# Moving the feed-forward blocks and the reload of their weights within the software-pipelined attention loop

A Trainium2 kernel in Tile, reviewed for correctness before it was run.

## The reference

~~~python
import numpy as np
import jax
import jax.numpy as jnp
def _softmax(x, axis=-1):
    return jax.nn.softmax(x, axis=axis)
def _gelu(x):
    return jax.nn.gelu(x, approximate=True)
def _silu(x):
    return jax.nn.silu(x)
def _sigmoid(x):
    return jax.nn.sigmoid(x)
def _layernorm(x, axis=-1, eps=1e-05):
    m = jnp.mean(x, axis=axis, keepdims=True)
    v = jnp.var(x, axis=axis, keepdims=True)
    return (x - m) / jnp.sqrt(v + eps)
def _scatter_add(tgt, idx, src, axis=0):
    return tgt.at[idx].add(src)
def _segment_sum(src, seg, n):
    return jax.ops.segment_sum(src, seg, n)
kernel_name = 'mk_seq_preln_d1_jaxref_r8_7dd5a8'
def setup_inputs(seed: int=0):
    np.random.seed(seed)
    _w = jnp.asarray
    def _L0_attn_setup():
        import jax, jax.numpy as jnp
        import numpy as np
        LN_EPS = 1e-05
        key = jax.random.key(seed)
        ks = jax.random.split(key, 4)
        B_, S, D = (32, 128, 128)
        return {'x': jax.random.normal(ks[0], (B_, S, D), dtype=jnp.float32), 'A': jax.random.normal(ks[1], (D, D), dtype=jnp.float32) * 0.01, 'B': jax.random.normal(ks[2], (D, D), dtype=jnp.float32) * 0.01, 'C': jax.random.normal(ks[3], (D, D), dtype=jnp.float32) * 0.01, 'gamma': jnp.ones((D,), dtype=jnp.float32), 'beta': jnp.zeros((D,), dtype=jnp.float32)}
    _L0_attn_in = _L0_attn_setup()
    def _L0_ffn_setup():
        import jax, jax.numpy as jnp
        import numpy as np
        DIM = 128
        DEPTH = 6
        HEADS = 16
        DIM_HEAD = 64
        WINDOW = 32
        INNER = HEADS * DIM_HEAD
        DIM_INNER = int(DIM * 4 * 2 / 3)
        QK_SCALE = 8.0
        def shift_tokens(t):
            a, s = jnp.split(t, 2, -1)
            s = jnp.pad(s, ((0, 0), (1, 0), (0, 0)))[:, :-1]
            return jnp.concatenate([a, s], -1)
        def l2norm(t):
            return t / jnp.maximum(jnp.linalg.norm(t, axis=-1, keepdims=True), 1e-12)
        def rotate_half(x):
            x1, x2 = jnp.split(x, 2, -1)
            return jnp.concatenate([-x2, x1], -1)
        def rotary_tables(n):
            half = jnp.arange(0, DIM_HEAD, 2, dtype=jnp.float32)
            inv_freq = 1.0 / 10000.0 ** (half / DIM_HEAD)
            t = jnp.arange(n, dtype=jnp.float32)
            freqs = t[:, None] * inv_freq[None, :]
            freqs = jnp.concatenate([freqs, freqs], -1)
            base_scale = (half + 0.4 * DIM_HEAD) / (1.4 * DIM_HEAD)
            power = (t - n // 2) / (WINDOW // 2)
            scale = base_scale[None, :] ** power[:, None]
            scale = jnp.concatenate([scale, scale], -1)
            return (freqs, scale)
        def local_attention(q, k, v):
            b, h, n, d = q.shape
            w = WINDOW
            nw = n // w
            bq = q.reshape(b, h, nw, w, d)
            bk = k.reshape(b, h, nw, w, d)
            bv = v.reshape(b, h, nw, w, d)
            def look(t):
                p = jnp.pad(t, ((0, 0), (0, 0), (1, 0), (0, 0), (0, 0)))
                return jnp.concatenate([p[:, :, :nw], p[:, :, 1:]], axis=3)
            bk2, bv2 = (look(bk), look(bv))
            seq = jnp.arange(n).reshape(nw, w)
            seq_p = jnp.pad(seq, ((1, 0), (0, 0)), constant_values=-1)
            jt = jnp.concatenate([seq_p[:nw], seq_p[1:]], axis=1)
            it = seq[:, :, None]
            jb = jt[:, None, :]
            mask = (it < jb) | (it > jb + w) | (jb == -1)
            sim = jnp.einsum('bhwie,bhwje->bhwij', bq, bk2) * QK_SCALE
            sim = jnp.where(mask, -jnp.finfo(sim.dtype).max, sim)
            attn = jax.nn.softmax(sim, -1)
            out = jnp.einsum('bhwij,bhwje->bhwie', attn, bv2)
            return out.reshape(b, h, n, d)
        def attn_layer(x, Wqkv, qs, ksc, Wo):
            b, n, _ = x.shape
            qkv = x @ Wqkv
            q, k, v = jnp.split(qkv, 3, -1)
            sh = lambda t: t.reshape(b, n, HEADS, DIM_HEAD).transpose(0, 2, 1, 3)
            q, k, v = (sh(q), sh(k), sh(v))
            q = l2norm(q) * qs
            k = l2norm(k) * ksc
            freqs, scale = rotary_tables(n)
            cos, sin = (jnp.cos(freqs), jnp.sin(freqs))
            q = q * cos * scale + rotate_half(q) * sin * scale
            inv = 1.0 / scale
            k = k * cos * inv + rotate_half(k) * sin * inv
            out = local_attention(q, k, v)
            out = out.transpose(0, 2, 1, 3).reshape(b, n, INNER)
            return out @ Wo
        def ffn_layer(x, g, bln, W1, b1, W2, b2):
            mu = x.mean(-1, keepdims=True)
            var = ((x - mu) ** 2).mean(-1, keepdims=True)
            xn = (x - mu) / jnp.sqrt(var + 1e-05) * g + bln
            hg = xn @ W1 + b1
            a, gate = jnp.split(hg, 2, -1)
            return a * jax.nn.gelu(gate, approximate=False) @ W2 + b2
        key = jax.random.key(seed)
        ks = jax.random.split(key, 8)
        B, N = (2, 256)
        init = lambda k, shape: jax.random.normal(k, shape, jnp.float32) * 0.02
        return {'x': jax.random.normal(ks[0], (B, N, DIM), jnp.float32), 'Wqkv': init(ks[1], (DEPTH, DIM, 3 * INNER)), 'q_scale': jnp.ones((DEPTH, DIM_HEAD), jnp.float32), 'k_scale': jnp.ones((DEPTH, DIM_HEAD), jnp.float32), 'Wo': init(ks[2], (DEPTH, INNER, DIM)), 'ln_g': jnp.ones((DEPTH, DIM), jnp.float32), 'ln_b': jnp.zeros((DEPTH, DIM), jnp.float32), 'W1': init(ks[3], (DEPTH, DIM, 2 * DIM_INNER)), 'b1': jnp.zeros((DEPTH, 2 * DIM_INNER), jnp.float32), 'W2': init(ks[4], (DEPTH, DIM_INNER, DIM)), 'b2': jnp.zeros((DEPTH, DIM), jnp.float32)}
    _L0_ffn_in = _L0_ffn_setup()
    _d = {'L0_attn_x': _L0_attn_in['x'], 'L0_attn_A': _L0_attn_in['A'], 'L0_attn_B': _L0_attn_in['B'], 'L0_attn_C': _L0_attn_in['C'], 'L0_attn_gamma': _L0_attn_in['gamma'], 'L0_attn_beta': _L0_attn_in['beta'], 'L0_ffn_Wqkv': _L0_ffn_in['Wqkv'], 'L0_ffn_q_scale': _L0_ffn_in['q_scale'], 'L0_ffn_k_scale': _L0_ffn_in['k_scale'], 'L0_ffn_Wo': _L0_ffn_in['Wo'], 'L0_ffn_ln_g': _L0_ffn_in['ln_g'], 'L0_ffn_ln_b': _L0_ffn_in['ln_b'], 'L0_ffn_W1': _L0_ffn_in['W1'], 'L0_ffn_b1': _L0_ffn_in['b1'], 'L0_ffn_W2': _L0_ffn_in['W2'], 'L0_ffn_b2': _L0_ffn_in['b2']}
    _x0 = _d['L0_attn_x']
    _d['L0_attn_x'] = jax.random.normal(jax.random.fold_in(jax.random.key(seed), 1), (8, 512, 128), dtype=_x0.dtype)
    del _x0
    return _d
def reference(L0_attn_x, L0_attn_A, L0_attn_B, L0_attn_C, L0_attn_gamma, L0_attn_beta, L0_ffn_Wqkv, L0_ffn_q_scale, L0_ffn_k_scale, L0_ffn_Wo, L0_ffn_ln_g, L0_ffn_ln_b, L0_ffn_W1, L0_ffn_b1, L0_ffn_W2, L0_ffn_b2):
    def _L0_attn_ref(x, A, B, C, gamma, beta):
        import jax, jax.numpy as jnp
        import numpy as np
        LN_EPS = 1e-05
        batch, seq_len, d = x.shape
        xb = jnp.einsum('bsd,ed->sbe', x, B)
        def step(h, xb_t):
            h = jnp.tanh(h @ A.T + xb_t)
            y = h @ C.T
            return (h, y)
        h0 = jnp.zeros((batch, d), dtype=x.dtype)
        _, ys = jax.lax.scan(step, h0, xb)
        out = jnp.transpose(ys, (1, 0, 2)) + x
        mu = jnp.mean(out, axis=-1, keepdims=True)
        var = jnp.mean(jnp.square(out - mu), axis=-1, keepdims=True)
        return (out - mu) * jax.lax.rsqrt(var + LN_EPS) * gamma + beta
    def _L0_ffn_ref(x, Wqkv, q_scale, k_scale, Wo, ln_g, ln_b, W1, b1, W2, b2):
        import jax, jax.numpy as jnp
        import numpy as np
        DIM = 128
        DEPTH = 6
        HEADS = 16
        DIM_HEAD = 64
        WINDOW = 32
        INNER = HEADS * DIM_HEAD
        DIM_INNER = int(DIM * 4 * 2 / 3)
        QK_SCALE = 8.0
        def shift_tokens(t):
            a, s = jnp.split(t, 2, -1)
            s = jnp.pad(s, ((0, 0), (1, 0), (0, 0)))[:, :-1]
            return jnp.concatenate([a, s], -1)
        def l2norm(t):
            return t / jnp.maximum(jnp.linalg.norm(t, axis=-1, keepdims=True), 1e-12)
        def rotate_half(x):
            x1, x2 = jnp.split(x, 2, -1)
            return jnp.concatenate([-x2, x1], -1)
        def rotary_tables(n):
            half = jnp.arange(0, DIM_HEAD, 2, dtype=jnp.float32)
            inv_freq = 1.0 / 10000.0 ** (half / DIM_HEAD)
            t = jnp.arange(n, dtype=jnp.float32)
            freqs = t[:, None] * inv_freq[None, :]
            freqs = jnp.concatenate([freqs, freqs], -1)
            base_scale = (half + 0.4 * DIM_HEAD) / (1.4 * DIM_HEAD)
            power = (t - n // 2) / (WINDOW // 2)
            scale = base_scale[None, :] ** power[:, None]
            scale = jnp.concatenate([scale, scale], -1)
            return (freqs, scale)
        def local_attention(q, k, v):
            b, h, n, d = q.shape
            w = WINDOW
            nw = n // w
            bq = q.reshape(b, h, nw, w, d)
            bk = k.reshape(b, h, nw, w, d)
            bv = v.reshape(b, h, nw, w, d)
            def look(t):
                p = jnp.pad(t, ((0, 0), (0, 0), (1, 0), (0, 0), (0, 0)))
                return jnp.concatenate([p[:, :, :nw], p[:, :, 1:]], axis=3)
            bk2, bv2 = (look(bk), look(bv))
            seq = jnp.arange(n).reshape(nw, w)
            seq_p = jnp.pad(seq, ((1, 0), (0, 0)), constant_values=-1)
            jt = jnp.concatenate([seq_p[:nw], seq_p[1:]], axis=1)
            it = seq[:, :, None]
            jb = jt[:, None, :]
            mask = (it < jb) | (it > jb + w) | (jb == -1)
            sim = jnp.einsum('bhwie,bhwje->bhwij', bq, bk2) * QK_SCALE
            sim = jnp.where(mask, -jnp.finfo(sim.dtype).max, sim)
            attn = jax.nn.softmax(sim, -1)
            out = jnp.einsum('bhwij,bhwje->bhwie', attn, bv2)
            return out.reshape(b, h, n, d)
        def attn_layer(x, Wqkv, qs, ksc, Wo):
            b, n, _ = x.shape
            qkv = x @ Wqkv
            q, k, v = jnp.split(qkv, 3, -1)
            sh = lambda t: t.reshape(b, n, HEADS, DIM_HEAD).transpose(0, 2, 1, 3)
            q, k, v = (sh(q), sh(k), sh(v))
            q = l2norm(q) * qs
            k = l2norm(k) * ksc
            freqs, scale = rotary_tables(n)
            cos, sin = (jnp.cos(freqs), jnp.sin(freqs))
            q = q * cos * scale + rotate_half(q) * sin * scale
            inv = 1.0 / scale
            k = k * cos * inv + rotate_half(k) * sin * inv
            out = local_attention(q, k, v)
            out = out.transpose(0, 2, 1, 3).reshape(b, n, INNER)
            return out @ Wo
        def ffn_layer(x, g, bln, W1, b1, W2, b2):
            mu = x.mean(-1, keepdims=True)
            var = ((x - mu) ** 2).mean(-1, keepdims=True)
            xn = (x - mu) / jnp.sqrt(var + 1e-05) * g + bln
            hg = xn @ W1 + b1
            a, gate = jnp.split(hg, 2, -1)
            return a * jax.nn.gelu(gate, approximate=False) @ W2 + b2
        for i in range(DEPTH):
            x = attn_layer(shift_tokens(x), Wqkv[i], q_scale[i], k_scale[i], Wo[i]) + x
            x = ffn_layer(shift_tokens(x), ln_g[i], ln_b[i], W1[i], b1[i], W2[i], b2[i]) + x
        return x
    x = L0_attn_x
    x = x + _L0_attn_ref(_layernorm(x, axis=-1), L0_attn_A, L0_attn_B, L0_attn_C, L0_attn_gamma, L0_attn_beta)
    x = x + _L0_ffn_ref(_layernorm(x, axis=-1), L0_ffn_Wqkv, L0_ffn_q_scale, L0_ffn_k_scale, L0_ffn_Wo, L0_ffn_ln_g, L0_ffn_ln_b, L0_ffn_W1, L0_ffn_b1, L0_ffn_W2, L0_ffn_b2)
    return x
_drawn_inputs = setup_inputs
def setup_inputs(seed=0):
    import zlib
    import numpy as np
    out = dict(_drawn_inputs(seed))
    spreads = {'L0_attn_gamma': (1.0, 0.2),
     'L0_attn_beta': (0.0, 0.1),
     'L0_ffn_q_scale': (1.0, 0.6),
     'L0_ffn_k_scale': (1.0, 0.6),
     'L0_ffn_ln_g': (1.0, 0.6),
     'L0_ffn_ln_b': (0.0, 0.8),
     'L0_ffn_b1': (0.0, 0.8),
     'L0_ffn_b2': (0.0, 0.304)}
    factors = {'L0_attn_A': 8.0,
     'L0_attn_B': 8.0,
     'L0_attn_C': 8.0,
     'L0_ffn_W1': 5.542,
     'L0_ffn_W2': 5.449}
    for name, (base, spread) in spreads.items():
        noise = np.random.default_rng([zlib.crc32(name.encode()), seed]).standard_normal(out[name].shape)
        drawn = base * np.exp(spread * noise) if base else spread * noise
        out[name] = jnp.asarray(drawn.astype(out[name].dtype))
    for name, factor in factors.items():
        out[name] = (out[name] * factor).astype(out[name].dtype)
    return out
~~~

## The kernel before

This version deadlocked:

~~~text
DeadlockException: Deadlock detected!
Tile wqkv1_9056 (needed by I-9057, InstDMACopy from kernel.py::107) is waiting for a slot of tag 'wqkv' of pool 'weights' (bufs=1); all of that tag's slots are held by wqkv0_105.
Tile wo1_9808 (needed by I-9809, InstDMACopy from kernel.py::114) is waiting for a slot of tag 'wo' of pool 'weights' (bufs=1); all of that tag's slots are held by wo0_109.
Tile w1_1_9810 (needed by I-9811, InstDMACopy from kernel.py::118) is waiting for a slot of tag 'w1' of pool 'weights' (bufs=1); all of that tag's slots are held by w1_0_111.
Tile w2_1_9812 (needed by I-9813, InstDMACopy from kernel.py::120) is waiting for a slot of tag 'w2' of pool 'weights' (bufs=1); all of that tag's slots are held by w2_0_113.
Tile xs_a0_7_8130 (needed by I-8131, InstMemset from kernel.py::238) is waiting for a slot of tag 'xs' of pool 'tmp' (bufs=2); all of that tag's slots are held by xs_a0_5_6093, xs_a0_6_7204.
Tile kT_0_6_0_7519 (needed by I-7520, InstMemset from kernel.py::338) is waiting for a slot of tag 'kT' of pool 'qk' (bufs=2); all of that tag's slots are held by kT_0_5_0_6408, kT_0_5_1_7059.
Tile xs_f0_0_6657 (needed by I-6658, InstMemset from kernel.py::238) is waiting for a slot of tag 'sq' of pool 'tmp' (bufs=4); all of that tag's slots are held by sq_0_5_1_0_6553, sq_0_5_1_1_6565, sq_0_5_1_2_6622, sq_0_5_1_3_6634.
[cut]
~~~

~~~python
from contextlib import ExitStack
import concourse.bass as bass
import concourse.tile as tile
from concourse import mybir
from concourse._compat import with_exitstack
F32 = mybir.dt.float32
BF16 = mybir.dt.bfloat16
AF = mybir.ActivationFunctionType
ALU = mybir.AluOpType
AX = mybir.AxisListType
PSUM = bass.MemoryType.PSUM
B, S, D = 8, 512, 128
P = 128
DEPTH = 6
HEADS = 16
DH = 64
WINDOW = 32
INNER = HEADS * DH
DI = 341
KC = [(0, 128), (128, 128), (256, 85)]
EPS = 1e-5
QK_SCALE = 8.0
NEG = -1.0e30
NPAIR = HEADS // 2
GP = 4
NG = NPAIR // GP
QB = 64
KB = QB + WINDOW
NT = S // P
NBLK = S // QB
VW = DH + 1
QU = DH // 2
NU = 4
RSQRT_SEED = float(0x5F3759DF)
I32 = mybir.dt.int32
TB = 64
PL = 13
@with_exitstack
def mk_seq_preln_kernel(
    ctx: ExitStack,
    tc: tile.TileContext,
    x: bass.AP,
    abc_t: bass.AP,
    gamma: bass.AP,
    beta: bass.AP,
    w_qkv: bass.AP,
    w_o: bass.AP,
    w_1: bass.AP,
    w_2: bass.AP,
    params: bass.AP,
    rope: bass.AP,
    mask: bass.AP,
    sel: bass.AP,
    sel_t: bass.AP,
    eye: bass.AP,
    out: bass.AP,
):
    nc = tc.nc
    const = ctx.enter_context(tc.tile_pool(name="const", bufs=1))
    state = ctx.enter_context(tc.tile_pool(name="state", bufs=1))
    wpool = ctx.enter_context(tc.tile_pool(name="weights", bufs=1))
    ident = const.tile([P, P], F32, name="ident")
    nc.sync.dma_start(ident, eye)
    abc = const.tile([P, 3, P], F32, name="abc")
    nc.sync.dma_start(abc, abc_t)
    dram = ctx.enter_context(
        tc.tile_pool(name="dram", bufs=1, space=bass.MemoryType.DRAM)
    )
    x1_d = dram.tile([P, NT, B, D], F32, name="x1_d")
    s1x = tc.tile_pool(name="s1x", bufs=1)
    s1p = s1x.__enter__()
    x1 = s1p.tile([P, NT, B, D], F32, name="x1")
    for c in range(S // P):
        nc.sync.dma_start(
            x1[:, c], x[:, c * P : (c + 1) * P, :].rearrange("b p d -> p b d")
        )
    gb = s1p.tile([P, 2, D], F32, name="gb")
    nc.scalar.dma_start(gb[:, 0, :], gamma.partition_broadcast(P))
    nc.scalar.dma_start(gb[:, 1, :], beta.partition_broadcast(P))
    par_sb = const.tile([P, DEPTH, PL], F32, name="par_sb")
    nc.scalar.dma_start(par_sb, params)
    rope_sb = const.tile([P, 2, 3, S], F32, name="rope_sb")
    nc.scalar.dma_start(rope_sb, rope)
    mask_sb = const.tile([P, 2, GP, KB], BF16, name="mask_sb")
    nc.scalar.dma_start(mask_sb, mask)
    ident_b = const.tile([P, P], BF16, name="ident_b")
    nc.vector.tensor_copy(ident_b, ident)
    vbufs = []
    for i in range(2):
        vb = const.tile([KB, NBLK, 2 * GP, VW], F32, name=f"vbuf{i}")
        nc.gpsimd.memset(vb[:, :, :, DH:], 1.0)
        vbufs.append(vb)
    rk = const.tile([P, NT, NU, QU], F32, name="rk")
    nc.gpsimd.memset(rk, 0.0)
    sel_sb = const.tile([P, QU], F32, name="sel_sb")
    nc.scalar.dma_start(sel_sb, sel)
    selt_sb = const.tile([P, P], F32, name="selt_sb")
    nc.scalar.dma_start(selt_sb, sel_t)
    epsb = const.tile([P, 1], F32, name="epsb")
    nc.vector.memset(epsb, EPS)
    ones_d = const.tile([P, P], F32, name="ones_d")
    nc.vector.memset(ones_d, 1.0 / D)
    xT = state.tile([P, B, S], F32, name="xT")
    def load_attn_weights(l):
        wqkv = wpool.tile([P, 3 * INNER], F32, tag="wqkv", name=f"wqkv{l}")
        for i in range(3):
            nc.sync.dma_start(
                wqkv[:, i * INNER : (i + 1) * INNER],
                w_qkv[l, :, i * INNER : (i + 1) * INNER],
            )
        return wqkv
    def load_wo(l):
        wo = wpool.tile([P, NPAIR, D], F32, tag="wo", name=f"wo{l}")
        nc.sync.dma_start(wo, w_o[l].rearrange("(c p) d -> p c d", p=P))
        return wo
    def load_ffn_weights(l):
        w1 = wpool.tile([P, 2 * DI], F32, tag="w1", name=f"w1_{l}")
        nc.sync.dma_start(w1, w_1[l])
        w2 = wpool.tile([P, 3, D], F32, tag="w2", name=f"w2_{l}")
        nc.sync.dma_start(
            w2[:, :2, :], w_2[l, : 2 * P, :].rearrange("(c p) d -> p c d", p=P)
        )
        nc.sync.dma_start(w2[: DI - 2 * P, 2, :], w_2[l, 2 * P :, :])
        return w1, w2
    wqkv = load_attn_weights(0)
    wo = load_wo(0)
    ffn_w = load_ffn_weights(0)
    with tc.tile_pool(name="s1", bufs=1) as s1, tc.tile_pool(
        name="s1w", bufs=3
    ) as s1w, tc.tile_pool(name="s1ps", bufs=2, space=PSUM) as s1ps:
        def layernorm(dst, src, nm):
            mv = s1w.tile([P, B, 2], F32, tag="mv", name=f"mv_{nm}")
            for b in range(B):
                st = s1w.tile([P, 6], F32, tag="st", name=f"st_{nm}_{b}", bufs=6)
                nc.vector.bn_stats(st, src[:, b, :])
                nc.vector.bn_aggr(mv[:, b, :], st)
            sd = s1w.tile([P, B], F32, tag="sd", name=f"sd_{nm}")
            nc.scalar.activation(sd, mv[:, :, 1], AF.Sqrt, bias=epsb)
            rs = s1w.tile([P, B], F32, tag="rs", name=f"rs_{nm}")
            nc.vector.reciprocal(rs, sd)
            for b in range(B):
                nc.vector.tensor_scalar(
                    dst[:, b, :],
                    src[:, b, :],
                    mv[:, b, 0:1],
                    rs[:, b : b + 1],
                    ALU.subtract,
                    ALU.mult,
                )
        def to_feature_major(src, put, nm):
            for q in range(B // 4):
                tp = s1ps.tile([P, 4, P], F32, tag="tp", name=f"tp_{nm}_{q}")
                for j in range(4):
                    nc.tensor.transpose(tp[:, j, :], src[:, 4 * q + j, :], ident)
                put(q, tp)
        xn = s1.tile([P, S // P, B, D], F32, name="xn")
        xnT = s1.tile([P, S, B], F32, name="xnT")
        hT = s1.tile([P, S, B], F32, name="hT")
        for c in range(S // P):
            layernorm(xn[:, c], x1[:, c], f"a{c}")
            def put(q, tp, c=c):
                nc.vector.tensor_copy(
                    xnT[:, c * P : (c + 1) * P, 4 * q : 4 * q + 4].rearrange(
                        "p t b -> p b t"
                    ),
                    tp,
                )
            to_feature_major(xn[:, c], put, f"a{c}")
        def project(k):
            xb = s1ps.tile([P, TB, B], F32, tag="xb", name=f"xb_{k}")
            nc.tensor.matmul(
                xb.rearrange("p t b -> p (t b)"),
                abc[:, 1, :],
                xnT[:, k * TB : (k + 1) * TB, :].rearrange("p t b -> p (t b)"),
                start=True,
                stop=True,
            )
            return xb
        xb = project(0)
        for k in range(S // TB):
            nxt = project(k + 1) if k + 1 < S // TB else None
            for tl in range(TB):
                t = k * TB + tl
                if t > 0:
                    nc.tensor.matmul(
                        xb[:, tl, :],
                        abc[:, 0, :],
                        hT[:, t - 1, :],
                        start=False,
                        stop=True,
                        skip_group_check=True,
                    )
                nc.scalar.activation(hT[:, t, :], xb[:, tl, :], AF.Tanh)
            xb = nxt
        for c in range(S // P):
            o = s1w.tile([P, B, D], F32, tag="o", name=f"o_{c}")
            for q in range(B // 4):
                yp = s1ps.tile([P, 4, D], F32, tag="yp", name=f"yp_{c}_{q}")
                for j in range(4):
                    nc.tensor.matmul(
                        yp[:, j, :],
                        hT[:, c * P : (c + 1) * P, 4 * q + j],
                        abc[:, 2, :],
                        start=True,
                        stop=True,
                    )
                nc.vector.tensor_add(
                    o[:, 4 * q : 4 * q + 4, :], yp, xn[:, c, 4 * q : 4 * q + 4, :]
                )
            layernorm(o, o, f"b{c}")
            nc.gpsimd.tensor_mul(
                o, o, gb[:, 0, :].unsqueeze(1).to_broadcast([P, B, D])
            )
            nc.gpsimd.tensor_add(
                o, o, gb[:, 1, :].unsqueeze(1).to_broadcast([P, B, D])
            )
            nc.gpsimd.tensor_add(x1[:, c], x1[:, c], o)
            nc.sync.dma_start(x1_d[:, c], x1[:, c])
            x2 = s1w.tile([P, B, D], F32, tag="o", name=f"x2_{c}")
            layernorm(x2, x1[:, c], f"c{c}")
            def put2(q, tp, c=c):
                nc.scalar.copy(xT[:, 4 * q : 4 * q + 4, c * P : (c + 1) * P], tp)
            to_feature_major(x2, put2, f"c{c}")
    s1x.__exit__(None, None, None)
    with tc.tile_pool(name="qk", bufs=2) as qkp, tc.tile_pool(
        name="ao", bufs=2
    ) as aop, tc.tile_pool(name="tmp", bufs=2) as tmp, tc.tile_pool(
        name="e", bufs=2
    ) as ep, tc.tile_pool(name="small", bufs=4) as small, tc.tile_pool(
        name="mm", bufs=4, space=PSUM
    ) as mmp, tc.tile_pool(name="acc", bufs=2, space=PSUM) as accp, tc.tile_pool(
        name="sc", bufs=1, space=PSUM
    ) as scp:
        def mm(nm):
            return mmp.tile([P, S], F32, tag="mm", name=nm)
        def shifted(b, nm, tag="xs", bufs=2):
            xs = tmp.tile([P, WINDOW + S], F32, tag=tag, name=f"xs_{nm}", bufs=bufs)
            nc.gpsimd.memset(xs[:, : WINDOW + 1], 0.0)
            nc.gpsimd.tensor_copy(xs[: D // 2, WINDOW:], xT[: D // 2, b, :])
            nc.gpsimd.tensor_copy(xs[D // 2 :, WINDOW + 1 :], xT[D // 2 :, b, : S - 1])
            return xs
        def rsqrt(y, x, nm):
            sh = list(x.shape)
            nc.vector.tensor_scalar(
                y.bitcast(I32), x.bitcast(I32), -0.5, RSQRT_SEED, ALU.mult, ALU.add
            )
            for k in range(3):
                a = small.tile(sh, F32, tag="nr_a", name=f"nra_{nm}_{k}", bufs=2)
                nc.vector.tensor_mul(a, y, y)
                nc.vector.scalar_tensor_tensor(a, x, -0.5, a, ALU.mult, ALU.mult)
                nc.vector.scalar_tensor_tensor(y, a, 1.5, y, ALU.add, ALU.mult)
        class Group:
            def __init__(self, l, b, g, wqkv):
                self.l, self.b, self.g = l, b, g
                self.wqkv = wqkv
                self.nm = f"{l}_{b}_{g}"
                self.turn = ((l * B + b) * NG + g) % 2
        def prepare(gr, xs):
            nm, wqkv = gr.nm, gr.wqkv
            gr.v = vbufs[gr.turn]
            sqs, ts = [], []
            def unit(c):
                isk, hg = divmod(c, 2)
                col = isk * INNER + (2 * gr.g + hg) * 2 * P
                sq = tmp.tile([P, 2, S], F32, tag="sq", name=f"sq_{nm}_{c}", bufs=4)
                t = tmp.tile([P, 2, S], F32, tag="t", name=f"t_{nm}_{c}", bufs=4)
                u = tmp.tile([P, 2, S], F32, tag="u", name=f"u_{nm}_{c}")
                for half, dst in enumerate((t, u)):
                    raw = mm(f"raw_{nm}_{c}_{half}")
                    nc.tensor.matmul(
                        raw,
                        wqkv[:, col + half * P : col + half * P + P],
                        xs[:, WINDOW:],
                        start=True,
                        stop=True,
                    )
                    nc.scalar.activation(sq[:, half, :], raw, AF.Square)
                    nc.vector.scalar_tensor_tensor(
                        dst,
                        raw.unsqueeze(1).to_broadcast([P, 2, S]),
                        par_sb[:, gr.l, 2 * isk + half : 2 * isk + half + 1],
                        rope_sb[:, isk, 1 - half : 3 - half, :],
                        ALU.mult,
                        ALU.mult,
                    )
                nc.gpsimd.tensor_add(t, t, u)
                sqs.append(sq)
                ts.append(t)
            def values(ks):
                col = 2 * INNER + gr.g * 2 * GP * DH
                for k in ks:
                    ps = mm(f"vps_{nm}_{k}")
                    nc.tensor.matmul(
                        ps[:KB],
                        xs[:, k * QB : k * QB + KB],
                        wqkv[:, col : col + 2 * GP * DH],
                        start=True,
                        stop=True,
                    )
                    nc.scalar.copy(
                        gr.v[:, k, :, :DH], ps[:KB].rearrange("p (h d) -> p h d", d=DH)
                    )
            unit(0)
            unit(1)
            yield
            unit(2)
            unit(3)
            yield
            nsq = mm(f"nsq_{nm}")
            for half in range(2):
                for c in range(NU):
                    nc.tensor.matmul(
                        nsq[c * QU : (c + 1) * QU, :],
                        sel_sb,
                        sqs[c][:, half, :],
                        start=(half == 0),
                        stop=(half == 1),
                        skip_group_check=True,
                    )
            ns = tmp.tile([P, S], F32, tag="ns", name=f"ns_{nm}", bufs=3)
            nc.scalar.copy(ns, nsq)
            nt = mm(f"nt_{nm}")
            for t in range(NT):
                nc.tensor.transpose(
                    nt[:, t * P : (t + 1) * P], ns[:, t * P : (t + 1) * P], ident
                )
            x = small.tile([P, NT, NU, 4], F32, tag="nr_x", name=f"nrx_{nm}", bufs=1)
            nc.vector.tensor_scalar_max(
                x, nt.rearrange("p (t c j) -> p t c j", c=NU, j=QU)[:, :, :, :4], 1e-24
            )
            rn = small.tile([P, NT, NU, 4], F32, tag="rn", name=f"rn_{nm}", bufs=1)
            rsqrt(rn, x, nm)
            nc.vector.tensor_copy(rk[:, :, :, :4], rn)
            values(range(0, NBLK // 2))
            yield
            gr.qT = qkp.tile([P, GP, S], F32, tag="qT", name=f"qT_{nm}")
            gr.kT = qkp.tile([P, GP, WINDOW + S], F32, tag="kT", name=f"kT_{nm}")
            nc.gpsimd.memset(gr.kT[:, :, :WINDOW], 0.0)
            kt = mm(f"kt_{nm}")
            for t in range(NT):
                nc.tensor.transpose(
                    kt[:, t * P : (t + 1) * P],
                    rk[:, t].rearrange("p c j -> p (c j)"),
                    ident,
                )
            kn = tmp.tile([P, S], F32, tag="ns", name=f"kn_{nm}", bufs=3)
            nc.scalar.copy(kn, kt)
            bcs = []
            for c in range(NU):
                bc = mm(f"bc_{nm}_{c}")
                rows = slice(c * QU, (c + 1) * QU)
                nc.tensor.matmul(bc, selt_sb[rows], kn[rows], start=True, stop=True)
                bcs.append(bc)
            for c in range(NU):
                isk, hg = divmod(c, 2)
                t = ts[c]
                f = tmp.tile([P, S], F32, tag="ns", name=f"f_{nm}_{c}", bufs=3)
                nc.scalar.copy(f, bcs[c])
                nc.gpsimd.tensor_mul(t, t, f.unsqueeze(1).to_broadcast([P, 2, S]))
                for par in range(2):
                    for pi in range(2):
                        src = t[par * DH + pi * QU : par * DH + (pi + 1) * QU]
                        for half in range(2):
                            r0 = par * DH + half * QU
                            if isk:
                                dst = gr.kT[r0 : r0 + QU, 2 * hg + pi, WINDOW:]
                            else:
                                dst = gr.qT[r0 : r0 + QU, 2 * hg + pi, :]
                            nc.sync.dma_start(dst, src[:, half, :])
            values(range(NBLK // 2, NBLK))
            yield
        def scores(gr, t):
            nm = f"{gr.nm}_{t}"
            sct = scp.tile([P, 2, S], F32, tag="sc", name=f"sc_{nm}")
            sc = sct[:, :, : GP * KB].rearrange("p a (i k) -> p a i k", k=KB)
            for blk in range(2):
                for par in range(2):
                    rows = slice(par * DH, (par + 1) * DH)
                    nc.tensor.matmul(
                        sc[blk * QB : (blk + 1) * QB, par],
                        ident_b[rows, rows],
                        mask_sb[rows, min(2 * t + blk, 1)],
                        start=True,
                        stop=False,
                        skip_group_check=True,
                    )
            for i in range(GP):
                for blk in range(2):
                    for par in range(2):
                        rows = slice(par * DH, (par + 1) * DH)
                        q0 = t * P + blk * QB
                        nc.tensor.matmul(
                            sc[blk * QB : (blk + 1) * QB, par, i, :],
                            gr.qT[rows, i, q0 : q0 + QB],
                            gr.kT[rows, i, q0 : q0 + KB],
                            start=False,
                            stop=True,
                            skip_group_check=True,
                        )
            mx = small.tile([P, 2, GP], F32, tag="mx", name=f"mx_{nm}")
            nc.vector.reduce_max(mx, sc, AX.X)
            e = ep.tile([P, 2, GP, KB], F32, tag="e", name=f"e_{nm}")
            nc.vector.tensor_sub(e, sc, mx.unsqueeze(3).to_broadcast([P, 2, GP, KB]))
            for par in range(2):
                nc.scalar.activation(e[:, par], e[:, par], AF.Exp, scale=QK_SCALE)
            return e
        def average(gr, t, e):
            nm = f"{gr.nm}_{t}"
            eTs = []
            for par in range(2):
                tp = accp.tile([P, GP, P], F32, tag="acc", name=f"tp_{nm}_{par}")
                for i in range(GP):
                    nc.tensor.transpose(tp[:KB, i, :], e[:, par, i, :], ident)
                eT = ep.tile([KB, GP, P], F32, tag=f"eT{par}", name=f"eT_{nm}_{par}")
                nc.scalar.copy(eT, tp[:KB])
                eTs.append(eT)
            ao = ep.tile([P, GP, 2, DH], F32, tag="ao", name=f"ao_{nm}")
            for par in range(2):
                av = accp.tile([P, GP, P], F32, tag="acc", name=f"av_{nm}_{par}")
                for i in range(GP):
                    for blk in range(2):
                        nc.tensor.matmul(
                            av[blk * QB : (blk + 1) * QB, i, :VW],
                            eTs[par][:, i, blk * QB : (blk + 1) * QB],
                            gr.v[:, 2 * t + blk, 2 * i + par, :],
                            start=True,
                            stop=True,
                        )
                rc = small.tile([P, GP], F32, tag="rc", name=f"rc_{nm}_{par}")
                nc.vector.reciprocal(rc, av[:, :, DH])
                nc.vector.tensor_mul(
                    ao[:, :, par, :],
                    av[:, :, :DH],
                    rc.unsqueeze(2).to_broadcast([P, GP, DH]),
                )
            at = accp.tile([P, GP, P], F32, tag="acc", name=f"at_{nm}")
            for i in range(GP):
                nc.tensor.transpose(
                    at[:, i, :], ao[:, i].rearrange("p a d -> p (a d)"), ident
                )
            nc.scalar.copy(gr.aoT[:, :, t * P : (t + 1) * P], at)
        def attend(gr):
            gr.aoT = aop.tile([P, GP, S], F32, tag="ao", name=f"ao_{gr.nm}")
            e = scores(gr, 0)
            for t in range(NT):
                nxt = scores(gr, t + 1) if t + 1 < NT else None
                average(gr, t, e)
                e = nxt
                yield
        def project_out(first, second, wo):
            l, b = first.l, first.b
            yp = mm(f"yo_{l}_{b}")
            for c in range(NPAIR):
                nc.tensor.matmul(
                    yp,
                    wo[:, c, :],
                    (first, second)[c // GP].aoT[:, c % GP, :],
                    start=(c == 0),
                    stop=(c == NPAIR - 1),
                )
            nc.vector.tensor_add(xT[:, b, :], yp, xT[:, b, :])
        def ffn_norm(l, b, xn):
            nm = f"{l}_{b}"
            xs = shifted(b, f"f{nm}", "sq", 4)
            mu = mm(f"mu_{nm}")
            nc.tensor.matmul(mu, ones_d, xs[:, WINDOW:], start=True, stop=True)
            ctr = tmp.tile([P, S], F32, tag="u", name=f"ctr_{nm}")
            nc.vector.tensor_sub(ctr, xs[:, WINDOW:], mu)
            sq = tmp.tile([P, S], F32, tag="sq", name=f"fsq_{nm}", bufs=4)
            nc.scalar.activation(sq, ctr, AF.Square)
            var = mm(f"var_{nm}")
            nc.tensor.matmul(var, ones_d, sq, start=True, stop=True)
            rs = tmp.tile([P, S], F32, tag="ns", name=f"rs_{nm}", bufs=3)
            nc.scalar.activation(rs, var, AF.Sqrt, bias=epsb)
            nc.vector.reciprocal(rs, rs)
            nc.vector.scalar_tensor_tensor(
                xn, ctr, par_sb[:, l, 4:5], rs, ALU.mult, ALU.mult
            )
            nc.gpsimd.tensor_scalar(xn, xn, par_sb[:, l, 5:6], None, ALU.add)
        def ffn_apply(l, b, xn, w1, w2):
            nm = f"{l}_{b}"
            prods = []
            for k, (k0, kn) in enumerate(KC):
                ap = mm(f"fa_{nm}_{k}")
                nc.tensor.matmul(
                    ap[:kn], w1[:, k0 : k0 + kn], xn, start=True, stop=True
                )
                gp = mm(f"fg_{nm}_{k}")
                nc.tensor.matmul(
                    gp[:kn], w1[:, DI + k0 : DI + k0 + kn], xn, start=True, stop=True
                )
                gl = tmp.tile([P, S], F32, tag="sq", name=f"gl_{nm}_{k}", bufs=4)
                nc.scalar.activation(
                    gl[:kn], gp[:kn], AF.Gelu, bias=par_sb[:kn, l, 10 + k : 11 + k]
                )
                pr = tmp.tile([P, S], F32, tag="t", name=f"pr_{nm}_{k}", bufs=4)
                nc.vector.scalar_tensor_tensor(
                    pr[:kn],
                    ap[:kn],
                    par_sb[:kn, l, 7 + k : 8 + k],
                    gl[:kn],
                    ALU.add,
                    ALU.mult,
                )
                prods.append(pr)
            yp = accp.tile([P, S], F32, tag="acc", name=f"yf_{nm}")
            for k, (k0, kn) in enumerate(KC):
                nc.tensor.matmul(
                    yp,
                    w2[:kn, k, :],
                    prods[k][:kn],
                    start=(k == 0),
                    stop=(k == len(KC) - 1),
                )
            nc.vector.scalar_tensor_tensor(
                xT[:, b, :],
                yp,
                par_sb[:, l, 6:7],
                xT[:, b, :],
                ALU.add,
                ALU.add,
            )
        def ffn(l, b0, ws):
            xn4 = aop.tile([P, GP, S], F32, tag="ao", name=f"xn4_{l}_{b0}")
            for j in range(GP):
                ffn_norm(l, b0 + j, xn4[:, j, :])
            for j in range(GP):
                ffn_apply(l, b0 + j, xn4[:, j, :], *ws)
        todo = [(l, b, g) for l in range(DEPTH) for b in range(B) for g in range(NG)]
        xs = None
        def start(n):
            nonlocal xs, wqkv
            l, b, g = todo[n]
            if l > 0 and b == 0 and g == 0:
                wqkv = load_attn_weights(l)
            if g == 0:
                xs = shifted(b, f"a{l}_{b}")
            gr = Group(l, b, g, wqkv)
            gr.part = prepare(gr, xs)
            return gr
        groups = {0: start(0)}
        for _ in range(2):
            next(groups[0].part)
        for n in range(-1, len(todo)):
            att = attend(groups[n]) if n >= 0 else None
            for t in range(NT):
                if att:
                    next(att)
                if t == 2 and n + 2 < len(todo):
                    groups[n + 2] = start(n + 2)
                m = n + 1 + t // 2
                if m < len(todo):
                    next(groups[m].part)
            if n < 0:
                continue
            gr = groups[n]
            if gr.g == 1:
                project_out(groups.pop(n - 1), groups.pop(n), wo)
                if gr.b == GP:
                    ffn(gr.l, 0, ffn_w)
                elif gr.b == B - 1:
                    ffn(gr.l, GP, ffn_w)
                    if gr.l + 1 < DEPTH:
                        wo = load_wo(gr.l + 1)
                        ffn_w = load_ffn_weights(gr.l + 1)
        for b in range(B):
            tp = mm(f"otp_{b}")
            for c in range(S // P):
                nc.tensor.transpose(
                    tp[:, c * P : (c + 1) * P], xT[:, b, c * P : (c + 1) * P], ident
                )
            xr = tmp.tile([P, NT, D], F32, tag="sq", name=f"xr_{b}", bufs=4)
            nc.sync.dma_start(xr, x1_d[:, :, b, :])
            ot = tmp.tile([P, NT, D], F32, tag="t", name=f"ot_{b}", bufs=4)
            nc.vector.tensor_add(ot, tp.rearrange("p (c d) -> p c d", d=D), xr)
            nc.sync.dma_start(out[b].rearrange("(c p) d -> p c d", p=P), ot)
def _constants():
    import ml_dtypes
    import numpy as np
    f = np.float32
    half = np.arange(0, DH, 2, dtype=f)
    inv_freq = f(1.0) / f(10000.0) ** (half / f(DH))
    t = np.arange(S, dtype=f)
    freqs = (t[:, None] * inv_freq[None, :]).astype(f)
    base = (half + f(0.4 * DH)) / f(1.4 * DH)
    power = (t - S // 2) / f(WINDOW // 2)
    scale = base[None, :] ** power[:, None]
    cos, sin = np.cos(freqs), np.sin(freqs)
    tabs = [[-sin * scale, cos * scale, sin * scale]]
    tabs += [[-sin / scale, cos / scale, sin / scale]]
    rope = np.stack([np.stack([np.tile(a.T, (4, 1)) for a in t], 1) for t in tabs], 1)
    rope = rope.astype(f)
    r = np.arange(QB)[:, None]
    c = np.arange(KB)[None, :]
    band = (r <= c) & (c <= r + WINDOW)
    mask = np.tile(np.stack([band & (c >= WINDOW), band], 1), (2, 1, 1))
    mask = np.repeat(np.where(mask, 0.0, NEG)[:, :, None, :], GP, 2)
    mask = mask.astype(ml_dtypes.bfloat16)
    row = np.arange(P) // QU
    sel = (row[:, None] == np.arange(QU)[None, :] % 4).astype(f)
    sel_t = np.tile(np.arange(QU)[:, None] == row[None, :], (4, 1)).astype(f)
    return {
        "rope": rope,
        "mask": mask,
        "sel": sel,
        "sel_t": sel_t,
        "eye": np.eye(P, dtype=f),
    }
def _layout(i):
    import numpy as np
    def col(a):
        return np.asarray(a).T
    q, k = i["L0_ffn_q_scale"], i["L0_ffn_k_scale"]
    cols = [np.tile(col(a)[h : h + QU], (4, 1)) for a in (q, k) for h in (0, QU)]
    cols += [col(i["L0_ffn_ln_g"]), col(i["L0_ffn_ln_b"]), col(i["L0_ffn_b2"])]
    w = np.asarray(i["L0_ffn_Wqkv"])
    qk = w[:, :, : 2 * INNER].reshape(DEPTH, D, 2 * HEADS // 4, 2, 2, 2, QU)
    qk = qk.transpose(0, 1, 2, 5, 4, 3, 6).reshape(DEPTH, D, 2 * INNER)
    w = np.concatenate([qk, w[:, :, 2 * INNER :]], 2)
    b1 = col(i["L0_ffn_b1"])
    for base in (0, DI):
        for k0, kn in KC:
            a = np.zeros((P, DEPTH), np.float32)
            a[:kn] = b1[base + k0 : base + k0 + kn]
            cols.append(a)
    a = [np.asarray(i[f"L0_attn_{n}"]).T for n in "ABC"]
    return {
        "x": np.asarray(i["L0_attn_x"]),
        "abc_t": np.stack(a, 1),
        "gamma": np.asarray(i["L0_attn_gamma"]),
        "beta": np.asarray(i["L0_attn_beta"]),
        "w_qkv": w,
        "w_o": np.asarray(i["L0_ffn_Wo"]),
        "w_1": np.asarray(i["L0_ffn_W1"]),
        "w_2": np.asarray(i["L0_ffn_W2"]),
        "params": np.stack(cols, -1),
    }
def kernel(**inputs):
    import numpy as np
    import concourse.bacc as bacc
    from concourse.bass_utils import run_bass_kernel_spmd
    nc = bacc.Bacc("TRN2", target_bir_lowering=False, num_devices=1)
    arrays, args = {}, {}
    for name, a in {**_layout(inputs), **_constants()}.items():
        a = np.ascontiguousarray(a)
        arrays[f"in_{name}"] = a
        args[name] = nc.dram_tensor(
            f"in_{name}", a.shape, mybir.dt.from_np(a.dtype), kind="ExternalInput"
        ).ap()
    args["out"] = nc.dram_tensor("out_0", (B, S, D), F32, kind="ExternalOutput").ap()
    with tile.TileContext(nc) as tc:
        mk_seq_preln_kernel(tc, **args)
    r = run_bass_kernel_spmd(nc, [arrays], core_ids=[0])
    return r.results[0]["out_0"]
~~~

## The change

The earlier schedule emitted each four-batch feed-forward block right after the output projection, while the next-but-one attention group already had its square and rotary tiles in flight. This version queues the block in a `later` list and runs it at `t == 2` of the following group. By then the pending group has finished its preparation, and the next group has not started. The reload of `w1` and `w2` is queued behind the last block that uses them, and whatever is still queued is run after the loop.

~~~diff
--- before.py
+++ after.py
@@ -1,5 +1,6 @@
 from contextlib import ExitStack
+from functools import partial
 import concourse.bass as bass
 import concourse.tile as tile
 from concourse import mybir
 from concourse._compat import with_exitstack
@@ -537,18 +538,26 @@
                 xs = shifted(b, f"a{l}_{b}")
             gr = Group(l, b, g, wqkv)
             gr.part = prepare(gr, xs)
             return gr
+        def renew(l):
+            nonlocal ffn_w
+            ffn_w = load_ffn_weights(l)
+        later = []
         groups = {0: start(0)}
         for _ in range(2):
             next(groups[0].part)
         for n in range(-1, len(todo)):
             att = attend(groups[n]) if n >= 0 else None
             for t in range(NT):
                 if att:
                     next(att)
-                if t == 2 and n + 2 < len(todo):
-                    groups[n + 2] = start(n + 2)
+                if t == 2:
+                    for f in later:
+                        f()
+                    later.clear()
+                    if n + 2 < len(todo):
+                        groups[n + 2] = start(n + 2)
                 m = n + 1 + t // 2
                 if m < len(todo):
                     next(groups[m].part)
             if n < 0:
@@ -556,14 +565,16 @@
             gr = groups[n]
             if gr.g == 1:
                 project_out(groups.pop(n - 1), groups.pop(n), wo)
                 if gr.b == GP:
-                    ffn(gr.l, 0, ffn_w)
+                    later.append(partial(ffn, gr.l, 0, ffn_w))
                 elif gr.b == B - 1:
-                    ffn(gr.l, GP, ffn_w)
+                    later.append(partial(ffn, gr.l, GP, ffn_w))
                     if gr.l + 1 < DEPTH:
                         wo = load_wo(gr.l + 1)
-                        ffn_w = load_ffn_weights(gr.l + 1)
+                        later.append(partial(renew, gr.l + 1))
+        for f in later:
+            f()
         for b in range(B):
             tp = mm(f"otp_{b}")
             for c in range(S // P):
                 nc.tensor.transpose(
~~~

## The check

The check is the build for the chip, then a run in the instruction-level simulator with its race detector on. The run must end, and the outputs must be finite and agree with the reference within bounds. The ways it can end:

A. it passes
B. a data race: two accesses to the same memory (SBUF, PSUM or DRAM) that nothing orders, a PSUM bank conflict among them
C. a semaphore race: a wait that different increments can meet, or an increment or clear that is not ordered with a wait and can change what the wait sees
D. deadlock or hang: instructions wait on each other for ever, whether the build finds the cycle, the simulator stops, or the run times out
E. NaN or inf turns up in an output or on the way
F. wrong values: finite, but they differ from the reference by more than the check allows
G. a read of memory that was never written or still holds another tile's data, or an access out of bounds
H. the build refuses the kernel: no space, an operand or instruction that the hardware rules do not allow, or a check of the builder such as low-precision accumulation
I. the chip stops the program with an error

## The review, before the run

**Why the old order locked.** At the end of iteration n, group n+2 had run `unit(0..3)` and held all four `sq` slots until its `nsq` matmuls. `ffn` then asked for an `sq` slot for `xs_f`. `nsq` needs an `mm` slot, and first writes within a tag go in code order, so it stood behind `mu`, which reads `xs_f`. That is a closed cycle.

**Test for the new order.** Suppose that at every first write, enough older tiles of the tag have their last access earlier in the code. Then the earliest unscheduled instruction can always run, so no slot deadlock exists. The tags below are checked this way.

- `sq` (4) and `t` (4): iteration n+1 runs parts 3 and 4 of group n+2 at t=0 and t=1. `nsq` and the rotary DMAs are therefore emitted before `later` runs, and `start(n+3)` comes after it. Each of `xs_f`, `fsq`, `gl` and `pr` is consumed within the block.
- `ao` in `aop` (2) deserves the least trust. The order is now aoT(n-1), aoT(n), aoT(n+1), `xn4`, aoT(n+2). The first two end at `project_out`. aoT(n+1) and `xn4` then fill both slots. aoT(n+2) must take `xn4`'s slot, because aoT(n+1) lives until the next `project_out`. A strict ring would block here, but slots come from a free pool, and `xn4` is dead after `ffn_apply`.
- `mm` (4): the four `bc` tiles fill the tag only after `kt` is copied to `kn`. Their copies need only `ns` slots, and f3 reuses f0's slot after its multiply.
- `acc` (2), `sc` (1), `e` (2), `u` (2) and `ns` (3): each older tile is consumed before its slot is needed. `yf` falls between two complete `average` calls.
- `xs` (2), `qT` and `kT` (2): the tile two back is finished. Attention n and preparation n+1 are the only live users of `qT` and `kT`.
- `wqkv` (1): layer l loads at `(l-1,7,0)`, t=2. Group `(l-1,7,1)` finished both `values` calls at t=1.
- `w1`, `w2` (1): `renew` is queued after `ffn(l, GP, ...)`, and `partial` captures the old tiles. `wo` reloads after its last projection.

**Data order.**
- Batches 0–3 get their FFN at `(l,5,0)`, before `start((l+1,0,0))` at `(l,7,0)`.
- Batches 4–7 get theirs at `(l+1,0,0)`, before batch 4 of that layer starts at `(l+1,3,0)`.
- The final block runs in the loop after the main one, before the output transposes.
- `prepare` and `attend` each yield four times and receive exactly four `next` calls. `later.clear()` prevents a second run.

**Memory.** PSUM takes 4 + 2 + 2 = 8 banks. SBUF comes to about 206 KiB of roughly 208. The deadlock report shows layer-0 groups already placed in these pools, and no tile size changed.

**PSUM bits.** `nsq` starts once per 32-row quadrant. In `sc`, each (blk, par) pair has its own quadrants and bank, so no start clears another open group. This matches the zero region in the Trainium skill's "PSUM — Partial Sum Buffer". In the recurrence, `project` sets the bits of the whole `xb` bank before the `start=False` additions.

**Layouts and numerics.**
- The weight permutation gives half, par, pi, lane, which matches the `src` rows and the `2 * hg + pi` pair.
- Rope signs, both mask bands and the ones column of V check out.
- -1e30 scaled by 8 stays finite, so exp gives 0.
- The rsqrt seed loses about a hundred integer steps in fp32, and three Newton steps repair that.

**Uninitialised reads.** `rk` is zeroed, the first 32 columns of `kT` are zeroed, and the 85-row chunk is sliced by `kn` everywhere.

**Races.** Every shared buffer is a Tile tile, `x1_d` and both `vbuf`s included. `vbuf` alternates by group parity.

The remaining doubt is the untested simulation of the integer seed and the `ao` slot choice.

A 0.86, B 0.02, C 0.01, D 0.05, E 0.01, F 0.02, G 0.01, H 0.01, I 0.01

Forecast: A.

## The result

The version passed the check.

## Why

**The riskiest place: the `sq` slots.** `todo` has two groups per batch, so `(0,4,1)` is n = 9 and `(0,5,1)` is n = 11. In the old order, trip 9 ran `unit(0)` to `unit(3)` of group 11 at t = 2 and t = 3, which wrote `sq_0_5_1_0` to `sq_0_5_1_3`. After `project_out` came `ffn`, whose first written tile is `xs_f0_0`. The `nsq` matmuls that read those four tiles came only in trip 10.

So the holder came first, the waiter second and the holder's last reader third. `xs_f0_0` waited for the four `sq` tiles. Their reader `nsq` needed an `mm` slot behind `mu`, and `mu` reads `xs_f0_0`. The report names exactly this waiter and these holders.

The new trip 10 runs part 3 (`nsq`) at t = 0 and part 4 (the rotary DMAs) at t = 1. At t = 2 come `for f in later:` and then `start(n + 2)`. All `sq` and `t` tiles of group 11 thus have their last access earlier in code than the block, and group 12 has written none.

Placing the queue at `t == 0` would restore the old order of `sq`, `xs_f` and `nsq`. At `t == 1`, `nsq` is out but the four `t` tiles still wait for part 4. `pr` would then wait for them while unread `fa` tiles fill `mm` ahead of `kt`. Neither variant was run.

**The `ao` tag, `bufs=2`.** First writes now go aoT(8), aoT(9), aoT(10), `xn4`, aoT(11). `project_out` in trip 9 frees the first two. aoT(10) lives until the `project_out` of trip 11, which also reads aoT(11). aoT(11) must therefore take the slot of `xn4`, last read in `ffn_apply`. A strict two-slot rotation would hand aoT(11) the slot of aoT(10) and lock. The pass speaks against such a rotation and agrees with slots taken as they come free. The old position did not need this.

**Weights.** `partial(ffn, gr.l, GP, ffn_w)` keeps the old `w1` and `w2`, and `partial(renew, gr.l + 1)` stands behind it in the list. Loading at once would have put the new tiles' first writes in code ahead of the old tiles' last reads. Whether that locks was not run. `wqkv` reloads inside `start` at t = 2 of trip `(l-1,7,0)`, after group `(l-1,7,1)` finished `values` at t = 1.

**Values.** The block for batches 4–7 runs in trip `(l+1,0,0)`, and batch 4 of that layer is first read by `start` in trip `(l+1,3,0)`. The last block is caught by the `for f in later:` after the loop. Without that line, batches 4–7 would leave without their final feed-forward.

**Not settled.** The two deferrals, `ffn` and `renew`, were never run apart. The deadlock report is cut. No printed line names an `mm` waiter, so the link from `nsq` to `mu` rests on the code and the rule of first writes. The other waiters fit as followers of the same cycle without being proved so. The pass gives no numerical margin, so it does not show how close the integer rsqrt seed comes to the bounds.

## On a chip

A simulator pass does not show that the results stay in bounds on a chip. The Trainium skill's "ScalarE: Activation LUTs" gives `exp` a measured error of up to 165 ULP on trn2 over inputs in [1,2), and this kernel also chains Tanh over 512 steps and uses Gelu and Sqrt. Nothing shown gives the chip's result or run time for this kernel.

## The review in hindsight

The forecast was right. The deciding step was to turn deadlock freedom into a test per tag: at each first write, enough older tiles must have their last access earlier in code. The review then counted that parts 3 and 4 of group n+2 fall at t=0 and t=1, before `later` runs.

It also found a place that the move made more delicate, aoT(n+2) taking the slot of `xn4`. It closed that with the free-pool rule instead of assuming a rotation, and the pass bears this out.

The account of the old cycle, through `nsq` standing behind `mu` in `mm`, agrees with the waiter and holders in the report. No real flaw shows. The remaining 0.05 on deadlock sat on the slot choice, where, by the slot count above, a strict rotation would have locked.

## What to carry to other kernels

When work is moved within a software pipeline, list for each shared tag the first writes in code order and mark where each older tile is last read. A tile whose holders are read only later in code can close a cycle through another tag, as `sq` did through `mm`. Check also the tags that were fine before: here the move freed `sq` but made `ao` depend on slots being taken as they come free. Queue a weight reload behind the last user of the old tile, and drain the queue after the loop.
